# A change to a kernel

A Trainium2 kernel in raw Bass. Each change is traced through the code before it is run; then its result is given, and at the end why.

## The inputs

The reference program's inputs, by name, type and shape:

~~~text
x: float32 [625, 768]
src: int32 [20625]
dst: int32 [20625]
L0_gnn_W: float32 [768, 768]
L0_gnn_b: float32 [768]
L0_mix_W_qkv: float32 [768, 2304]
L0_mix_W_proj: float32 [768, 768]
L0_mix_b_proj: float32 [768]
L0_mix_proj_mat: float32 [266, 64]
L0_ffn_gate_w: float32 [768, 16]
L0_ffn_gate_b: float32 [16]
L0_ffn_fc1_w: float32 [16, 768, 1536]
L0_ffn_fc1_b: float32 [16, 1536]
L0_ffn_ln_w: float32 [16, 1536]
L0_ffn_ln_b: float32 [16, 1536]
L0_ffn_fc2_w: float32 [16, 1536, 768]
L0_ffn_fc2_b: float32 [16, 768]
~~~

## The kernel

This version passes the check below. Parts that the changes do not touch are left out, as marked.

~~~python
import math
from contextlib import ExitStack
import concourse.bass as bass
from concourse import mybir
F32 = mybir.dt.float32
F32R = mybir.dt.float32r
BF16 = mybir.dt.bfloat16
F16 = mybir.dt.float16
I32 = mybir.dt.int32
U32 = mybir.dt.uint32
ALU = mybir.AluOpType
ACT = mybir.ActivationFunctionType
AX = mybir.AxisListType
N, D = 625, 768
TP, NT = 125, 5
C = D // 128
EDGES = 20625
ET = EDGES // TP
HALF = 313
PACK = 4096
CHUNK, CHUNKS = 28, 5
LASTC = ET - CHUNK * CHUNKS
TILES = ET
RING = 4
H, HD, M = 12, 64, 266
MAIN = 256
TAIL = M - MAIN
TAILS = H * TAIL
MC = 112
LR = 96
E, F = 16, 1536
FC = F // 128
LN_EPS, FEAT_EPS = 1e-5, 1e-4
NEG = -1e9
TOPK = 3
SLOTS = 128
BLOCKS = NT + (E - 1) + (N * TOPK - (E - 1)) // SLOTS
TW = BLOCKS + 2
ROUND = 12582912.0
EXPERT, LAST_OF, NEW_BEFORE = range(3)
RMAX = bass.bass_isa.ReduceOp.max
AHEAD = [(0, 1, 2), (3, 4), (5,), (), (), ()]
TSPLIT = [(0, 320), (320, N)]
FIRST_TILES, PAUSE, STEPS_WITH_TILES = 18, 4, 90
WIDE = 100
GATE = 96
GATES_TOGETHER = NT - 1
FIXED = NT - 1
KEY_SQUARES_FROM, DEGREES_FROM, QUERY_SQUARES_FROM = 14, 34, 44
HALVES = [("h", 0), ("h", 1), ("v", 0), ("v", 1), ("k", 0), ("k", 1), ("q", 0), ("q", 1)]
POOL_W1 = 0
END_TURN_AT = 6
# ... lines 53 to 69 left out
STEP_TILES = spread_tiles()
def tiles_by(group):
    return FIRST_TILES + sum(STEP_TILES[:3 * group])
class Chain:
    def __init__(self, eng, sem, base=0):
        self.eng, self.sem, self.base, self.n = eng, sem, base, 0
    def __call__(self, ins):
        ins.then_inc(self.sem, 1)
        self.n += 1
        self.eng.wait_ge(self.sem, self.base + self.n)
def row(v):
    return v.rearrange("(a n) -> a n", a=1)
def rsqrt(dve, link, y, v, eps, half, tmp):
    link(dve.tensor_scalar(half, v, eps, 0.5, ALU.add, ALU.mult))
    link(dve.tensor_scalar(y.bitcast(I32), half.bitcast(I32), 1, None, ALU.arith_shift_right))
    link(dve.tensor_scalar(y.bitcast(I32), y.bitcast(I32), -1.0, float(0x5F3759DF - 0x400000 - 0x80000000), ALU.mult, ALU.add))
    for _ in range(3):
        if v.shape[-1] == 1:
            link(dve.scalar_tensor_tensor(out=tmp, in0=y, scalar=half, in1=y, op0=ALU.mult, op1=ALU.mult))
        else:
            link(dve.tensor_tensor(tmp, y, y, ALU.mult))
            link(dve.tensor_tensor(tmp, tmp, half, ALU.mult))
        link(dve.scalar_tensor_tensor(out=y, in0=tmp, scalar=1.5, in1=y, op0=ALU.subtract, op1=ALU.mult))
def gps_kernel(nc, x, src, dst, gnn_w, gnn_b, w_qkv, w_proj, b_proj, proj_mat, gate_w, gate_b,
               fc1_w, fc1_b, ln_w, ln_b, fc2_w, fc2_b, out, xn2_dram, table_dram):
    ctx = ExitStack()
    with ctx:
        base0 = (nc.sbuf_base + 31) // 32 * 32
        def at(name, offset, shape, dt=F32):
            return nc.alloc_sbuf_tensor_at(name, shape, dt, offset=base0 + offset)
# ... lines 100 to 106 left out
        LOOP = 27 * KB6
# ... lines 108 to 116 left out
        SMALL = LOOP + 30720 + 3104
# ... lines 118 to 148 left out
        ohs = at("ohs", 104192, [TP, RING, N], BF16)
        ohd = at("ohd", 109216, [TP, RING, HALF + 1], BF16)
        pk = at("pk", 111744, [TP, NT, HALF])
        pkh = at("pkh", 177920, [TP, NT, HALF])
        iota_n = at("iota_n", 118016, [TP, N], F16)
        iota_i = at("iota_i", 146944, [TP, N], I32)
        bias2 = at("bias2", 66560, [TP, 2, D], F32)
        sqk = at("sqk", 18432, [128, C, N])
        sqq = at("sqq", 0, [128, C, N])
        r0 = 24 * KB6
        def rt(name, shape, dt=F32):
            nonlocal r0
            size = 4 if dt != BF16 else 2
            t = at(name, r0, shape, dt)
            r0 += (math.prod(shape[1:]) * size + 31) // 32 * 32
            return t
        cmp1 = rt("cmp1", [TP, NT, E, E], BF16)
        cmp2 = rt("cmp2", [TP, NT, E, E], BF16)
        bcmp = rt("bcmp", [128, TW, E])
        assert r0 >= 147456 + 2 * D * 4
        sc = rt("sc", [TP, NT, E])
        pr = rt("pr", [TP, NT, E])
        mx = rt("mx", [TP, NT])
        rank = rt("rank", [TP, NT, E])
        comb = rt("comb", [TP, NT, E])
        member = rt("member", [TP, NT, E], BF16)
        pos = rt("pos", [TP, NT, E])
        quo = rt("quo", [TP, NT, E])
        pick = rt("pick", [TP, 2, NT, E])
        slotf = rt("slotf", [TP, TOPK, NT])
        total = rt("total", [128, NT, E])
        nblk = rt("nblk", [128, E])
        base = rt("base", [128, E])
        btmp = rt("btmp", [128, E, E])
        biota_i = rt("biota_i", [128, TW], I32)
        biota = rt("biota", [128, TW])
        bsum = rt("bsum", [128, TW])
        gateb = rt("gateb", [TP, E])
        gatew = rt("gatew", [128, C * E + GATE - E])
        padt = rt("padt", [128, TW, 2], I32)
        selw = rt("selw", [128, E, 128], BF16)
        assert r0 <= LOOP, r0 - LOOP
        bl = at("bl", 0, [80, F + D])
        padrow = at("padrow", 4 * KB6, [1, D])
        prow = at("prow", 177920, [MC, 3, 2 * HD])
        lnrow = at("lnrow", 177920 + 1536, [LR, 4, 128])
        s0 = SMALL
        def small(name, shape, dt=F32):
            nonlocal s0
            size = 2 if dt in (BF16, F16) else 4
            t = at(name, s0, shape, dt)
            s0 += (math.prod(shape[1:]) * size + 31) // 32 * 32
            return t
        assert SMALL >= 184320 + NT * D * 4
        ident = small("ident", [128, 128])
        lnwb = small("lnwb", [128, 2, E, FC])
        lnw, lnb = lnwb[:, 0, :, :], lnwb[:, 1, :, :]
        src_i = at("src_i", s0, [TP, 2, ET], I32)
        ef = at("ef", s0 + 1344, [TP, 3, ET])
        bsplit = small("bsplit", [128, F + D], BF16)
        projt = at("projt", s0, [128, M])
        nbias = at("nbias", s0 + 1472, [TP, 4, 60])
        lnst = at("lnst", s0 + 1472, [TP, NT, 2, 6])
        lnmv = at("lnmv", s0 + 1728, [TP, NT, 2])
        lnrs = at("lnrs", s0 + 1792, [TP, 5, NT])
        sel2 = at("sel2", s0 + 3488, [128, WIDE + 10])
        diag = at("diag", s0 + 2496, [TAILS, H])
        dinv = at("dinv", s0 + 2752, [TP, 5, NT])
        kmax = at("kmax", s0 + 2880, [128, 4])
        rden = at("rden", s0 + 2592, [TP, 2, 6])
        prefix = at("prefix", s0 + 2944, [TP, 128], BF16)
        onesb = at("onesb", s0 + 3200, [TP, 128], BF16)
        kmax5 = at("kmax5", s0 + 3456, [TP, 5])
        s0 += 4096
        table = small("table", [128, TW, 2], I32)
        shared = small("shared", [128, NT, 2], I32)
        sharedf = small("sharedf", [128, NT])
        pair = at("pair", s0, [TP, TOPK, NT, 2], I32)
        slot = at("slot", s0 + 160, [TP, TOPK, NT], U32)
        tri = at("tri", s0 + 256, [128, E, E], BF16)
        s0 += 768
        btab = small("btab", [128, 3, TW + 1], I32)
        st6 = small("st6", [128, 3, 6])
        mv = small("mv", [128, 2])
        rs = small("rs", [128, 4])
        gidx = small("gidx", [128, 1], U32)
        sidx = small("sidx", [128, 2], U32)
        xpad = small("xpad", [128, C])
        ones = small("ones", [128, WIDE])
        assert base0 + s0 <= nc.sbuf_usable_end, (base0 + s0, nc.sbuf_usable_end)
        bank = [ctx.enter_context(nc.psum_tensor(f"bank{b}", [128, 512], F32)) for b in range(8)]
        hid_ps = bank[0:3]
        tr_ps = bank[3:6]
        y_ps = bank[6:8]
        def sem(name):
            return ctx.enter_context(nc.semaphore(name))
        plan, uses, turn = {}, [0] * 8, 0
        def groups(keys, banks):
            nonlocal turn
            for key in keys:
                b = banks[turn % len(banks)]
                turn += 1
                uses[b] += 1
                plan[key] = (b, uses[b])
        R3, R8 = [5, 6, 7], list(range(8))
        T8 = [("c", c) for c in range(C)] + [("l", 0), ("l", 4)]
        groups([("pt", 0)], R3)
        groups([("xt",) + k for k in T8], R3)
        groups([("lt", 0)], R3)
        groups([("h", i, s) for s in range(2) for i in range(NT)], R3)
        groups([("v", i, s) for s in range(2) for i in range(NT)], R3)
        groups([("k", o, s) for o in range(C) for s in range(2)], R3)
        groups([("q", o, s) for o in range(C) for s in range(2)], R3)
        turn = 0
        groups([("sqk", 0), ("deg", 0), ("sqq", 0)], [0, 1, 2])
        groups([("ddk", i, h) for i in range(NT) for h in range(H)], R8)
        groups([("gnn", i, s) for i in range(NT) for s in range(2)], R8)
        for g in range(2):
            groups([("kvt", g)], R8)
            for h in range(6 * g, 6 * g + 6):
                groups([("kv", h)], R8)
                if h % 2:
                    groups([("ddq", 0, h - 1), ("ddq", 0, h)], R8)
        turn = 0
        R6 = [0, 1, 2, 3, 4, 5]
        for i in range(NT):
            groups([("q1t", i, 0)], R6)
            for p in range(H // 2):
                if p + 1 < H // 2:
                    groups([("q1t", i, p + 1)], R6)
                if p == 2:
                    groups([("tail", i)], R6)
                if i + 1 < NT:
                    groups([("ddq", i + 1, 2 * r + k) for r in AHEAD[p] for k in range(2)], R6)
        for i in range(NT):
            before_o, turn = turn, 0
            groups([("o", i, 0), ("o", i, 1)], [6, 7])
            turn = before_o
        turn = 0
        groups([("at",) + k for k in T8], R8)
        def two(name, i, banks):
            for s in range(2):
                groups([(name, i, s)], [banks[s]])
        two("pj", 0, (0, 1))
        two("pj", 1, (6, 7))
        two("x2", 0, (3, 4))
        two("pj", 2, (0, 1))
        groups([("gate", 0)], [5])
        two("x2", 1, (3, 4))
        two("pj", 3, (6, 7))
        two("x2", 2, (3, 4))
        two("x2", 3, (6, 7))
        two("pj", 4, (6, 7))
        two("x2", 4, (6, 7))
        groups([("gate", 1)], [7])
        groups([("cnt", 0)], [6])
        groups([("pos", 0)], [7])
        full = [sem(f"full{b}") for b in range(8)]
        free = [sem(f"free{b}") for b in range(8)]
        def fill(pe, key):
            b, n = plan[key]
            if n > 1:
                pe.wait_ge(free[b], n - 1)
            return bank[b]
        def filled(last, key):
            last.then_inc(full[plan[key][0]], 1)
        def read(eng, key):
            b, n = plan[key]
            eng.wait_ge(full[b], n)
            return bank[b]
        def emptied(ins, key):
            ins.then_inc(free[plan[key][0]], 1)
        def sems(names):
            return [sem(n) for n in names.split()]
        ld_x = [sem(f"ld_x{i}") for i in range(NT)]
        ld_idx, ld_bias, ld_proj, ld_gate, ld_ln, ld_wp, ld_eb, ld_gb, ld_table = sems(
            "ld_idx ld_bias ld_proj ld_gate ld_ln ld_wp ld_eb ld_gb ld_table")
        st_x1 = [sem(f"st_x1_{i}") for i in range(NT)]
        st_xn2 = [sem(f"st_xn2_{i}") for i in range(NT)]
        st_padrow, st_pad, st_slot = sems("st_padrow st_pad st_slot")
        ld_w = {name: sem(f"ld_w_{name}") for name in "hvkq"}
# ... lines 330 to 346 left out
        def done(eng, key):
            b, n = plan[key]
            eng.wait_ge(full[b], n)
        def taken(eng, key):
            b, n = plan[key]
            eng.wait_ge(free[b], n)
        def turn_tokens(pe, name, rows, ready, per_tile, after=lambda n: None):
            for n, (kind, k) in enumerate(T8):
                ps = fill(pe, (name, kind, k))
                if kind == "c":
                    todo = [(k, i, i) for i in range(4)]
                else:
                    todo = [(c, 4, c - k) for c in range(k, min(C, k + 4))]
                for c, i, place in todo:
                    pe.wait_ge(ready, per_tile * (i + 1))
                    last = pe.transpose(ps[:, place * TP:(place + 1) * TP], rows[:, i, 128 * c:128 * c + 128], ident[0:TP, 0:TP])
                filled(last, (name, kind, k))
                after(n)
        def take_turned(act, name, to):
            for kind, k in T8:
                ps = read(act, (name, kind, k))
                if kind == "c":
                    ins = act.activation(to[:, k, 0:4 * TP], ps[:, 0:4 * TP], ACT.Copy)
                else:
                    n = min(C, k + 4) - k
                    ins = act.activation(to[:, k:k + n, 4 * TP:N],
                                         ps[:, 0:n * TP].rearrange("p (c t) -> p c t", t=TP), ACT.Copy)
                emptied(ins, (name, kind, k))
        def all_turned(eng, name):
            for kind, k in T8:
                taken(eng, (name, kind, k))
        def edge(plane, t):
            return ef[:, plane, bass.ds(t, 1)]
        def high_half(name, s):
            return {"h": hi_h[s], "v": (hi_v, hi_a)[s], "k": (hi_b, hi_a)[s], "q": (hi_b, hi_a)[s]}[name]
        def split_high(act, name, s):
            act.wait_ge(ld_w[name], 16)
            act.activation(high_half(name, s)[:, :, :], wraw[name][:, :, 384 * s:384 * s + 384], ACT.Copy).then_inc(half_hi, 1)
        def split_low(dve, name, s):
            dve.wait_ge(half_hi, HALVES.index((name, s)) + 1)
            dve.tensor_tensor(wlow[name][:, :, 384 * s:384 * s + 384], wraw[name][:, :, 384 * s:384 * s + 384],
                              high_half(name, s)[:, :, :].bitcast(F32), ALU.subtract).then_inc(half_lo, 1)
        def wait_half(pe, name, s):
            pe.wait_ge(half_lo, HALVES.index((name, s)) + 1)
        def unit(w, second, u):
            return w[:, 2 * u:2 * u + 2, :].rearrange("p c n -> p (c n)") if second else w[:, u, :]
        def split_hi(act, second, e, units):
            for u in units:
                act.wait_ge((ld_w2 if second else ld_w1)[u], 16 * e + 16)
                act.activation(unit(w2hi if second else w1hi, second, u), unit(w2raw if second else w1raw, second, u),
                               ACT.Copy).then_inc(w2_hi if second else w1_hi, 1)
        def pools(second, u):
            return not second and u == POOL_W1
        def split_lo(eng, second, e, units):
            mine = eng.engine == mybir.EngineType.Pool
            low = (w2_lo_pool if mine else w2_lo) if second else (w1_lo_pool if mine else w1_lo)
            for u in units:
                if pools(second, u) == mine:
                    eng.wait_ge(w2_hi if second else w1_hi, C * e + u + 1)
                    eng.tensor_tensor(unit(w2lo if second else w1lo, second, u), unit(w2raw if second else w1raw, second, u),
                                      unit(w2hi if second else w1hi, second, u).bitcast(F32), ALU.subtract).then_inc(low, 1)
        def wait_split(pe, second, e, u):
            per_expert = len([v for v in range(C) if pools(second, v) == pools(second, u)])
            before = len([v for v in range(u) if pools(second, v) == pools(second, u)])
            if pools(second, u):
                pe.wait_ge(w2_lo_pool if second else w1_lo_pool, per_expert * e + before + 1)
            else:
                pe.wait_ge(w2_lo if second else w1_lo, per_expert * e + before + 1)
        def entry(eng, r, j, top):
            return eng.value_load(btab[0:1, r, bass.ds(j, 1)], min_val=0, max_val=top)
        def block_count(eng, r, less):
            return eng.value_load(btab[0:1, r, TW:TW + 1], min_val=NT + E - 1 - less, max_val=BLOCKS - less)
        def with_first(eng, j, do):
            with eng.If(entry(eng, LAST_OF, j, 1)):
                do(eng, False, entry(eng, EXPERT, j + 1, E - 1))
        def with_second(eng, j, do):
            with eng.If(entry(eng, NEW_BEFORE, j, 1)):
                do(eng, True, entry(eng, EXPERT, j - 1, E - 1))
        def high(*units):
            return lambda eng, second, e: split_hi(eng, second, e, units)
        def low(*units):
            return lambda eng, second, e: split_lo(eng, second, e, units)
        block = ctx.enter_context(nc.Block())
        @block.sync
        def _(sp):
# ... lines 432 to 452 left out
            def load(second, e, u):
                if second:
                    sp.dma_start(w2raw[:, 2 * u:2 * u + 2, :], fc2_units[bass.ds(e, 1), :, 2 * u:2 * u + 2, :]
                                 .rearrange("a p c n -> (a p) c n")).then_inc(ld_w2[u], 16)
                else:
                    sp.dma_start(w1raw[:, u, :], fc1_units[bass.ds(e, 1), :, u, :]
                                 .rearrange("a p n -> (a p) n")).then_inc(ld_w1[u], 16)
            done(sp, ("kv", H - 1))
# ... lines 461 to 470 left out
            for u in range(3):
                load(True, 0, u)
            for i in range(NT):
                sp.wait_ge(x1_ok, i + 1)
                sp.dma_start(out[TP * i:TP * i + TP, :], xs[:, i, :]).then_inc(st_x1[i], 16)
                if i == NT - 1:
                    load(True, 0, 3)
                sp.wait_ge(xn2_ok, i + 1)
                sp.dma_start(xn2_dram[TP * i:TP * i + TP, :], xn2[:, i, :]).then_inc(st_xn2[i], 16)
            for u in (4, 5):
                load(True, 0, u)
            sp.wait_ge(st_slot, 16 * TOPK * NT)
            sp.dma_start(table[:, :, :], table_dram.rearrange("(p w) a -> p w a", p=128)).then_inc(ld_table, 16)
            sp.wait_ge(btab_ok, 1)
            nb = sp.value_load(btab[0:1, LAST_OF, TW:TW + 1], min_val=NT + E - 1, max_val=BLOCKS)
            def load_first(j):
                with sp.If(entry(sp, LAST_OF, j, 1)):
                    e = entry(sp, EXPERT, j + 1, E - 1)
                    for u in range(C):
                        sp.wait_ge(w1_used, C * j + u + 1)
                        load(False, e, u)
            def load_second(j):
                with sp.If(entry(sp, NEW_BEFORE, j, 1)):
                    e = entry(sp, EXPERT, j - 1, E - 1)
                    for u in range(C):
                        sp.wait_ge(w2_used, C * j + u + 1)
                        load(True, e, u)
            with sp.Fori(FIXED, nb) as j:
                load_second(j)
# ... lines 500 to 502 left out
        def _(pool):
            pool.iota(iota_i[:, :], [[1, N]], base=0, channel_multiplier=0).then_inc(iota_ok, 1)
            pool.memset(ident[:, :], 0.0)
            pool.memset(onesb[:, :], 1.0)
            pool.memset(prefix[:, :], 1.0)
            pool.memset(tri[:, :, :], 1.0)
# ... lines 509 to 544 left out
            pool.memset(padt[:, :, 1], 0)
            pool.iota(shared[:, :, 0], [[TP, NT]], base=0, channel_multiplier=1).then_inc(shared_rows, 1)
            pool.memset(shared[:, :, 1], 0).then_inc(shared_rows, 1)
            pool.iota(pair[:, :, :, 0], [[0, TOPK], [TP, NT]], base=0, channel_multiplier=1).then_inc(route_const, 2)
            pool.memset(gatew[:, C * E:], 0.0).then_inc(gate_pad, 1)
# ... lines 550 to 552 left out
            pool.wait_ge(shared_rows, 2)
            pool.tensor_copy(sharedf[:, :], shared[:, :, 0]).then_inc(shared_rows, 1)
            pool.wait_ge(shared_rows, 3)
            pool.affine_select(out=sharedf[:, :], in_=sharedf[:, :], compare_op=ALU.is_ge, fill=float(N), base=TP - 1,
                               pattern=[[0, NT]], channel_multiplier=-1).then_inc(shared_rows, 1)
            pool.wait_ge(shared_rows, 4)
            pool.tensor_copy(shared[:, :, 0], sharedf[:, :]).then_inc(shared_rows, 1)
            pool.memset(selw[:, :, :], 0.0).then_inc(sel_ok, 1)
            for g in range(3):
# ... lines 562 to 571 left out
            def gather_shared(b):
                pool.wait_ge(st_xn2[b], 16)
                if b > 1:
                    pool.wait_ge(x_turned, b - 1)
                    pool.wait_ge(gathered, 16 * (b - 1))
                pool.dma_start(xg[0:TP, :], xn2_dram[TP * b:TP * b + TP, :]).then_inc(gathered, 16)
            pool.sem_inc(gidx_ok, NT - 1)
            def gather(b):
                pool.tensor_copy(gidx[:, 0:1], table[:, bass.ds(b, 1), 0]).then_inc(gidx_ok, 1)
                pool.wait_ge(gidx_ok, b)
                pool.sem_inc(passed, 1)
                pool.indirect_dma_start(out=xg[:, :], out_offset=None, in_=xn2_dram,
                                        in_offset=bass.IndirectOffsetOnAxis(ap=gidx[:, 0:1], axis=0)).then_inc(gathered, 16)
            def take_shared(j):
                pool.wait_ge(shared_ok, 1)
                pool.tensor_copy(sidx[:, :], shared[:, j - 1, :]).then_inc(sidx_ok, 1)
            def take_slots(j):
                pool.tensor_copy(sidx[:, :], table[:, bass.ds(j - 1, 1), :].rearrange("p w a -> p (w a)")).then_inc(sidx_ok, 1)
            def scatter(j):
                pool.wait_ge(sidx_ok, j)
                pool.wait_ge(y_ok, j + 1)
                pool.sem_inc(passed, 1)
                pool.indirect_dma_start(out=out, out_offset=bass.IndirectOffsetOnAxis(ap=sidx[:, 0:1], axis=0),
                                        in_=ysb[:, :], in_offset=None, bounds_check=N - 1, oob_is_err=False,
                                        compute_op=ALU.add).then_inc(scattered, 16)
                pool.wait_ge(scattered, 16 * j)
            def low_beside_gelu(j):
                def do(eng, second, e):
                    eng.wait_ge(fc1_ok, 3 * j + 1)
                    split_lo(eng, second, e, (POOL_W1,))
                return do
            def gather_after(j):
                pool.wait_ge(x_turned, j + 1)
                pool.wait_ge(gathered, 16 * j + 16)
                gather(j + 2)
# ... lines 607 to 616 left out
            for k in range(TOPK):
                for i in range(NT):
                    pool.indirect_dma_start(
                        out=table_dram, out_offset=bass.IndirectOffsetOnAxis(ap=slot[:, k, i:i + 1], axis=0),
                        in_=pair[:, k, i, :], in_offset=None).then_inc(st_slot, 16)
            scatter(2)
# ... lines 623 to 630 left out
            pool.wait_ge(btab_ok, 1)
            nb = pool.value_load(btab[0:1, LAST_OF, TW:TW + 1], min_val=NT + E - 1, max_val=BLOCKS)
            low_beside_gelu(NT - 1)(pool, False, 1)
            gather_after(NT - 1)
# ... lines 635 to 649 left out
        def _(dve):
            link = Chain(dve, dve_own)
            def norm(rows, to, p, own):
                width = rows.shape[-1]
                step = 512 if width % 512 == 0 else 384
                parts = width // step
                for n in range(parts):
                    last = dve.bn_stats(st6[0:p, n, :], rows[:, n * step:(n + 1) * step])
                own(last)
                dve.sem_inc(passed, 1)
                own(dve.bn_aggr(mv[0:p, :], st6[0:p, 0:parts, :]))
                rsqrt(dve, own, rs[0:p, 3:4], mv[0:p, 1:2], LN_EPS, rs[0:p, 1:2], rs[0:p, 2:3])
                return dve.tensor_scalar(to, rows, mv[0:p, 0:1], rs[0:p, 3:4], ALU.subtract, ALU.mult)
# ... lines 663 to 671 left out
            def one_hots(a, b):
                for t in range(a, b):
                    used = t - RING
                    if used >= 0 and (used + 1) % CHUNK == 0:
                        dve.wait_ge(adj_full, used // CHUNK + 1)
                    elif used >= 0:
                        dve.wait_ge(oh_free, used + 1 - used // CHUNK)
                    k = t % RING
                    dve.tensor_scalar(ohs[:, k, :], iota_n[:, :], ef[:, 0, t:t + 1], None, ALU.is_equal)
                    dve.tensor_scalar(ohd[:, k, 0:HALF], iota_n[:, 0:HALF], ef[:, 1, t:t + 1], ef[:, 2, t:t + 1],
                                      ALU.is_equal, ALU.mult).then_inc(oh_ready, 1)
# ... lines 683 to 695 left out
            def x_stats(i):
                dve.wait_ge(ld_x[i], 32)
                for n in range(2):
                    ins = dve.bn_stats(lnst[:, i, n, :], xs[:, i, 384 * n:384 * n + 384])
                return ins
            def x_lower(kind, k):
                dve.wait_ge(xhi_ok, T8.index((kind, k)) + 1)
                ps = bank[plan[("xt", kind, k)][0]]
                if kind == "c":
                    ins = dve.tensor_tensor(xlo[:, k, 0:4 * TP], ps[:, 0:4 * TP], xhi[:, k, 0:4 * TP].bitcast(F32), ALU.subtract)
                else:
                    n = min(C, k + 4) - k
                    ins = dve.tensor_tensor(xlo[:, k:k + n, 4 * TP:N], ps[:, 0:n * TP].rearrange("p (c t) -> p c t", t=TP),
                                            xhi[:, k:k + n, 4 * TP:N].bitcast(F32), ALU.subtract)
                emptied(ins, ("xt", kind, k))
# ... lines 711 to 781 left out
            def add_messages(i):
                for s in range(2):
                    ps = read(dve, ("gnn", i, s))
                    part = xs[:, i, 384 * s:384 * s + 384]
                    emptied(dve.scalar_tensor_tensor(out=part, in0=ps[0:TP, 0:384], scalar=dinv[:, 3, i:i + 1], in1=part,
                                                     op0=ALU.mult, op1=ALU.add), ("gnn", i, s))
            def k_features(i):
                dve.wait_ge(kexp_ok, i + 1)
                main = kfeat[:, i, :, 0:MAIN]
                dve.tensor_scalar(main, main, FEAT_EPS, ratio, ALU.add, ALU.mult)
                dve.tensor_scalar(ktail[:, i, :, :], kfeat[:, i, :, MAIN:M], FEAT_EPS, ratio, ALU.add, ALU.mult).then_inc(k1_ok, 1)
# ... lines 793 to 797 left out
            def q_bias(i, p):
                n = H * i + 2 * p
                for h in (2 * p, 2 * p + 1):
                    ps = read(dve, ("ddq", i, h))
                    last = dve.tensor_reduce(nbias[:, 3, H * i + h:H * i + h + 1], ps[0:TP, 0:M], AX.X, ALU.max, negate=True)
                link(last)
                dve.tensor_tensor(nbias[:, 3, n:n + 2], nbias[:, 3, n:n + 2], nbias[:, 1, n:n + 2],
                                  ALU.subtract).then_inc(qbias_ok, 1)
            def q_features(i, g):
                heads = slice(6 * g, 6 * g + 6)
                for h in range(6 * g, 6 * g + 6):
                    taken(dve, ("ddq", i, h))
                main = q1[i % 2][:, heads, 0:MAIN]
                dve.tensor_scalar(main, main, FEAT_EPS, ratio, ALU.add, ALU.mult)
                dve.tensor_scalar(q1tail[:, i % 2, heads, :], q1[i % 2][:, heads, MAIN:M], FEAT_EPS, ratio,
                                  ALU.add, ALU.mult).then_inc(q1_ok, 1)
# ... lines 814 to 826 left out
            def bias_part(p):
                if p == 0:
                    dve.wait_ge(ld_eb, 96)
                    link(dve.tensor_copy(bsplit[0:80, :], bl[:, :]))
                    link(dve.tensor_tensor(bl[:, :], bl[:, :], bsplit[0:80, :], ALU.subtract))
                elif p == 1:
                    dve.tensor_copy(bsplit[32:32 + E, :], bl[32:32 + E, :])
                    link(dve.tensor_copy(bsplit[64:64 + E, :], bl[64:64 + E, :]))
                elif p == 3:
                    link(dve.tensor_tensor(bl[64:64 + E, :], bl[64:64 + E, :], bsplit[64:64 + E, :], ALU.subtract))
                else:
                    dve.tensor_copy(bsplit[64:64 + E, :], bl[64:64 + E, :]).then_inc(bsplit_ok, 1)
# ... lines 839 to 860 left out
            def x1_and_norm(i):
                for s in range(2):
                    ps = read(dve, ("pj", i, s))
                    part = xs[:, i, 384 * s:384 * s + 384]
                    last = dve.tensor_tensor(part, ps[0:TP, 0:384], part, ALU.add)
                    emptied(last, ("pj", i, s))
                taken(dve, ("pj", i, 1))
                dve.sem_inc(x1_ok, 1)
                norm(xs[:, i, :], xn2[:, i, :], TP, link).then_inc(xn2_ok, 1)
            def x_low_shared():
                dve.wait_ge(xthi_ok, 1)
                dve.wait_ge(xt_zero, 1)
                dve.tensor_tensor(xtlo[:, :, 0:TP], xn2t[:, 0, :, :], xthi[:, :, 0:TP].bitcast(F32), ALU.subtract).then_inc(xtlo_ok, 1)
            def x_low(b):
                dve.wait_ge(xthi_ok, b + 1)
                dve.tensor_tensor(xtlo[:, 0:4, :].rearrange("p c t -> p (c t)"), tr_ps[0][:, :],
                                  xthi[:, 0:4, :].rearrange("p c t -> p (c t)").bitcast(F32), ALU.subtract)
                dve.tensor_tensor(xtlo[:, 4:6, :].rearrange("p c t -> p (c t)"), tr_ps[1][:, 0:256],
                                  xthi[:, 4:6, :].rearrange("p c t -> p (c t)").bitcast(F32), ALU.subtract).then_inc(xtlo_ok, 1)
            STEPS = 11
            def hidden_low(j, hi=hthi, lo=htlo):
                dve.wait_ge(hthi_ok, j)
                dve.tensor_tensor(lo[:, :, :].rearrange("p c t -> p (c t)"), hid[:, :],
                                  hi[:, :, :].rearrange("p c t -> p (c t)").bitcast(F32), ALU.subtract).then_inc(htlo_ok, 1)
            def normalise(j):
                dve.wait_ge(gelu_ok, 3 * j + 3)
                norm(hid[:, :], hid[:, :], 128, Chain(dve, ln_own, STEPS * j)).then_inc(ln_ok, 1)
            def take_gates(g, a, b):
                ps = read(dve, ("gate", g))
                dve.wait_ge(ld_gb, 16)
                emptied(dve.tensor_tensor(sc[:, a:b, :], ps[0:TP, 0:GATE * (b - a)].rearrange("p (i x) -> p i x", x=GATE)[:, :, 0:E],
                                          gateb[:, :].unsqueeze(1).broadcast_to([TP, b - a, E]), ALU.add), ("gate", g))
            def scores():
                for g in range(2):
                    taken(dve, ("gate", g))
                link(dve.memset(sc[:, :, 0:1], NEG))
                link(dve.tensor_reduce(mx[:, :], sc[:, :, :], AX.X, ALU.max))
                dve.tensor_tensor(sc[:, :, :], sc[:, :, :], mx[:, :].unsqueeze(2).broadcast_to([TP, NT, E]),
                                  ALU.subtract).then_inc(sc_ok, 1)
# ... lines 900 to 902 left out
            def probabilities():
                dve.wait_ge(ex_ok, 1)
                link(dve.tensor_reduce(mx[:, :], sc[:, :, :], AX.X, ALU.add))
                link(dve.reciprocal(mx[:, :], mx[:, :]))
                link(dve.tensor_tensor(pr[:, :, :], sc[:, :, :], mx[:, :].unsqueeze(2).broadcast_to([TP, NT, E]), ALU.mult))
                dve.tensor_tensor(cmp1[:, :, :, :], other, mine, ALU.is_gt)
                link(dve.tensor_tensor(cmp2[:, :, :, :], other, mine, ALU.is_equal))
            def members():
                link(dve.tensor_tensor(cmp2[:, :, :, :], cmp2[:, :, :, :], before, ALU.mult))
                link(dve.tensor_tensor(cmp1[:, :, :, :], cmp1[:, :, :, :], cmp2[:, :, :, :], ALU.add))
                link(dve.tensor_reduce(rank[:, :, :], cmp1[:, :, :, :], AX.X, ALU.add))
                link(dve.tensor_scalar(member[:, :, :], rank[:, :, :], float(TOPK), None, ALU.is_lt))
                link(dve.tensor_tensor(comb[:, :, :], member[:, :, :], pr[:, :, :], ALU.mult))
                dve.memset(member[:, :, 0:1], 1.0).then_inc(member_ok, 1)
                dve.wait_ge(shared_rows, 2)
                dve.tensor_scalar(shared[0:TP, :, 1].bitcast(F32), comb[:, :, 0], 1.0, None, ALU.add).then_inc(shared_ok, 1)
            def take_places():
                ps = read(dve, ("cnt", 0))
                emptied(dve.tensor_copy(total[:, :, :], ps[:, 0:NT * E].rearrange("p (i e) -> p i e", e=E)), ("cnt", 0))
                ps = read(dve, ("pos", 0))
                emptied(dve.tensor_copy(pos[:, :, :], ps[0:TP, 0:NT * E].rearrange("p (i e) -> p i e", e=E)), ("pos", 0))
                taken(dve, ("cnt", 0))
                taken(dve, ("pos", 0))
                for i in range(1, NT):
                    link(dve.tensor_tensor(total[:, i, :], total[:, i, :], total[:, i - 1, :], ALU.add))
                link(dve.tensor_tensor(pos[:, 1:NT, :], pos[:, 1:NT, :], total[0:TP, 0:NT - 1, :], ALU.add))
# ... lines 929 to 971 left out
            x1_and_norm(NT - 1)
            split_lo(dve, True, 0, range(1))
            dve.wait_ge(st_x1[1], 16)
            dve.wait_ge(st_x1[2], 16)
            hidden_low(1)
            split_lo(dve, True, 0, range(1, 4))
            take_gates(1, GATES_TOGETHER, NT)
            scores()
            split_lo(dve, True, 0, range(4, 5))
            normalise(1)
            x_low(2)
            split_lo(dve, True, 0, range(5, C))
            probabilities()
            hidden_low(2)
# ... lines 986 to 993 left out
            dve.wait_ge(btab_ok, 1)
            nb = dve.value_load(btab[0:1, LAST_OF, TW:TW + 1], min_val=NT + E - 1, max_val=BLOCKS)
            end = block_count(dve, EXPERT, 1)
            with dve.Fori(FIXED, end) as j:
# ... lines 998 to 1010 left out
        def _(act):
# ... lines 1012 to 1042 left out
            def counts(c):
# ... lines 1044 to 1049 left out
                for b in range(NT):
                    act.activation(pk[:, b, :], bank[b][0:TP, 0:HALF], ACT.Copy).then_inc(adj_read, 1)
                act.wait_ge(adj_read, NT * c + NT)
                act.activation(pkh[:, :, :], pk[:, :, :], ACT.Copy, scale=1.0 / PACK, bias=-0.4375).then_inc(rounded, 1)
# ... lines 1054 to 1057 left out
            def square(name, chunks):
                to, of = (sqk, kt) if name == "k" else (sqq, qt)
                for o in chunks:
                    taken(act, (name, o, 1))
                    taken(act, (name, o, 0))
                    act.activation(to[:, o, :], of[:, o, :], ACT.Square).then_inc(sq_ok, 1)
            def take_rows(name, i, s):
                ps = read(act, (name, i, s))
                if name == "h":
                    ins = act.activation(hrow[:, i, 384 * s:384 * s + 384], ps[0:TP, 0:384], ACT.Copy)
                else:
                    ins = act.activation(vext[:, i, 6 * s:6 * s + 6, 0:HD],
                                         ps[0:TP, 0:384].rearrange("p (h d) -> p h d", d=HD), ACT.Copy)
                emptied(ins, (name, i, s))
            def take_columns(name, o):
                for s, (a, b) in enumerate(TSPLIT):
                    ps = read(act, (name, o, s))
                    to = kt if name == "k" else qt
                    emptied(act.activation(to[:, o, a:b], ps[:, 0:b - a], ACT.Copy, scale=HD ** -0.25), (name, o, s))
            def counts_within(a, b):
                for c in range(CHUNKS + 1):
                    if a < min(CHUNK * c + CHUNK, TILES) <= b:
                        counts(c)
# ... lines 1081 to 1113 left out
            def q_exp(i, p):
                for h in (2 * p, 2 * p + 1):
                    n = H * i + h
                    ps = read(act, ("ddq", i, h))
                    act.wait_ge(qbias_ok, H // 2 * i + p + 1)
                    emptied(act.activation(q1[i % 2][:, h, :], ps[0:TP, 0:M], ACT.Exp, bias=nbias[:, 3, n:n + 1]), ("ddq", i, h))
            def take_pair(i, p):
                ps = read(act, ("q1t", i, p))
                n = H // 2 * i + p
                if n >= 2:
                    act.wait_ge(q1t_used, n - 1)
                emptied(act.activation(q1t[:, n % 2, :, :], ps[:, 0:4 * TP].rearrange("p (m t) -> p m t", m=4), ACT.Copy),
                        ("q1t", i, p))
            def take_tail(i):
                ps = read(act, ("tail", i))
                if i >= 2:
                    done(act, ("o", i - 2, 1))
                emptied(act.activation(q1tt[:, i % 2, :], ps[0:TAILS, 0:TP], ACT.Copy), ("tail", i))
# ... lines 1132 to 1151 left out
            def take_xn2(i):
                for s, n in ((0, 4), (1, 2)):
                    ps = read(act, ("x2", i, s))
                    emptied(act.activation(xn2t[:, i % 2, 4 * s:4 * s + n, :],
                                           ps[:, 0:n * TP].rearrange("p (c t) -> p c t", t=TP), ACT.Copy), ("x2", i, s))
            def x_high_shared():
                act.wait_ge(xt_zero, 1)
                for s in range(2):
                    taken(act, ("x2", 0, s))
                act.activation(xthi[:, :, 0:TP], xn2t[:, 0, :, :], ACT.Copy).then_inc(xthi_ok, 1)
# ... lines 1162 to 1166 left out
            def hidden_scale(j, e):
                act.wait_ge(h_turned, j)
                for c in range(FC):
                    last = act.activation(hid[:, 128 * c:128 * c + 128], tr_ps[c // 4][:, 128 * (c % 4):128 * (c % 4) + 128],
                                          ACT.Identity, scale=lnw[:, bass.ds(e, 1), c], bias=lnb[:, bass.ds(e, 1), c])
                last.then_inc(v_scaled, 1)
            def hidden_high(j, hi=hthi):
                act.wait_ge(v_scaled, j)
                act.activation(hi[:, :, :].rearrange("p c t -> p (c t)"), hid[:, :], ACT.Copy).then_inc(hthi_ok, 1)
            def gelu(j):
                for n in range(3):
                    act.wait_ge(fc1_ok, 3 * j + n + 1)
                    act.activation(hid[:, 512 * n:512 * n + 512], hid_ps[n][:, :], ACT.Gelu).then_inc(gelu_ok, 1)
            def x_high(b):
                act.wait_ge(x_turned, b)
                act.activation(xthi[:, 0:4, :].rearrange("p c t -> p (c t)"), tr_ps[0][:, :], ACT.Copy)
                act.activation(xthi[:, 4:6, :].rearrange("p c t -> p (c t)"), tr_ps[1][:, 0:256], ACT.Copy).then_inc(xthi_ok, 1)
            def weigh(j):
                act.wait_ge(fc2_ok, j)
                act.wait_ge(sidx_ok, j)
                act.activation(ysb[:, 0:384], y_ps[0][:, 0:384], ACT.Copy, scale=sidx[:, 1:2].bitcast(F32))
                act.activation(ysb[:, 384:768], y_ps[1][:, 0:384], ACT.Copy, scale=sidx[:, 1:2].bitcast(F32)).then_inc(y_ok, 1)
# ... lines 1189 to 1193 left out
            for i in range(2):
                act.wait_ge(st_xn2[i], 16)
            split_hi(act, True, 0, range(2))
            hidden_scale(1, 0)
            split_hi(act, True, 0, range(2, 3))
            act.wait_ge(st_x1[0], 16)
            hidden_high(1)
            act.wait_ge(st_xn2[2], 16)
            act.wait_ge(st_xn2[3], 16)
            split_hi(act, True, 0, range(3, 4))
            take_xn2(4)
            done(act, ("gate", 1))
            act.wait_ge(st_xn2[4], 16)
            split_hi(act, True, 0, range(4, 5))
            act.wait_ge(htlo_ok, 1)
            gelu(1)
            split_hi(act, True, 0, range(5, C))
            x_high(2)
            act.wait_ge(sc_ok, 1)
# ... lines 1213 to 1227 left out
            act.wait_ge(btab_ok, 1)
            nb = act.value_load(btab[0:1, LAST_OF, TW:TW + 1], min_val=NT + E - 1, max_val=BLOCKS)
            end = block_count(act, EXPERT, 1)
            with act.Fori(FIXED, end) as j:
# ... lines 1232 to 1254 left out
        def _(pe):
            pe.wait_ge(const_ok, 3)
            def count(a, b):
                for t in range(a, b):
                    c, k = divmod(t, CHUNK)
                    pe.wait_ge(oh_ready, t + 1)
                    ends = k == CHUNK - 1 or t == TILES - 1
                    for m in range(NT):
                        if k == 0 and c:
                            pe.wait_ge(adj_read, NT * (c - 1) + m + 1)
                        last = pe.matmul(bank[m][0:TP, 0:HALF], ohs[:, t % RING, TP * m:TP * m + TP],
                                         ohd[:, t % RING, 0:HALF], start=k == 0, stop=ends)
                    last.then_inc(adj_full if ends else oh_free, 1)
# ... lines 1268 to 1283 left out
            def half_square(name, o, i):
                of, key = (sqk, ("sqk", 0)) if name == "k" else (sqq, ("sqq", 0))
                first, last_one = o == 0 and i == 0, o == C - 1 and i == NT - 1
                ps = fill(pe, key) if first else bank[plan[key][0]]
                pe.wait_ge(sq_ok, (0 if name == "k" else C) + o + 1)
                last = pe.matmul(ps[0:TP, WIDE * i:WIDE * i + WIDE], of[:, o, TP * i:TP * i + TP],
                                 sel2[:, 10 - 2 * o:10 - 2 * o + WIDE], start=first, stop=last_one)
                if last_one:
                    filled(last, key)
            def degree(o, b):
                ps = fill(pe, ("deg", 0)) if o == 0 and b == 0 else bank[plan[("deg", 0)][0]]
                pe.wait_ge(adj_ok, 1)
                last = pe.matmul(ps[0:TP, WIDE * o:WIDE * o + WIDE], adj[:, b, TP * o:TP * o + TP], ones[0:TP, :],
                                 start=b == 0, stop=b == NT - 1)
                if o == NT - 1 and b == NT - 1:
                    filled(last, ("deg", 0))
            def aside(place):
                n = place - KEY_SQUARES_FROM
                if 0 <= n < C * NT:
                    half_square("k", n // NT, n % NT)
                n = place - QUERY_SQUARES_FROM
                if 0 <= n < (C - 1) * NT:
                    half_square("q", n // NT, n % NT)
                n = place - DEGREES_FROM
                if 0 <= n < NT * NT:
                    degree(n // NT, n % NT)
            def beside(group, part):
                n = 3 * group + part
                if n < len(STEP_TILES):
                    a = FIRST_TILES + sum(STEP_TILES[:n])
                    count(a, a + STEP_TILES[n])
# ... lines 1315 to 1356 left out
            def project(name, of, i, h):
                ps = fill(pe, (name, i, h))
                r = HD * (h % 2)
                filled(pe.matmul(ps[0:TP, 0:M], of[r:r + HD, h // 2, TP * i:TP * i + TP], projt[r:r + HD, :],
                                 start=True, stop=True), (name, i, h))
            taken(pe, ("pt", 0))
            for i in range(NT):
# ... lines 1364 to 1394 left out
            def turn_pair(i, p):
                ps = fill(pe, ("q1t", i, p))
                for k in range(4):
                    last = pe.transpose(ps[:, TP * k:TP * k + TP], q1[i % 2][:, 2 * p + k // 2, 128 * (k % 2):128 * (k % 2) + 128],
                                        ident[0:TP, 0:TP])
                filled(last, ("q1t", i, p))
            def attend(i, p):
                g = p // 3
                ps = fill(pe, ("o", i, g)) if p % 3 == 0 else bank[plan[("o", i, g)][0]]
                taken(pe, ("q1t", i, p))
                for k in range(4):
# ... lines 1406 to 1410 left out
                if p % 3 == 2:
                    taken(pe, ("tail", i))
                    filled(pe.matmul(ps[0:TP, 0:6 * (HD + 1)], q1tt[:, i % 2, :], kvt[:, 6 * g:6 * g + 6, :], start=False, stop=True), ("o", i, g))
            for g in range(2):
                taken(pe, ("kvt", g))
# ... lines 1416 to 1432 left out
                    attend(i, p)
            for i in range(NT):
                for g in range(2):
                    taken(pe, ("o", i, g))
            pe.wait_ge(const_ok, 3)
            turn_tokens(pe, "at", ao, const_ok, 0)
            all_turned(pe, "at")
            pe.wait_ge(ld_wp, 32)
            pe.wait_ge(ld_gate, 16)
            pe.wait_ge(gate_pad, 1)
            def project_out(i):
                for s in range(2):
                    ps = fill(pe, ("pj", i, s))
                    for c in range(C):
                        last = pe.matmul(ps[0:TP, 0:384], aot[:, c, TP * i:TP * i + TP],
                                         (wpa[:, c, 384 * s:384 * s + 384] if c < 4 else wpb[:, c - 4, 384 * s:384 * s + 384]),
                                         start=c == 0, stop=c == C - 1)
                    filled(last, ("pj", i, s))
            def turn_xn2(i):
                for s, n in ((0, 4), (1, 2)):
                    ps = fill(pe, ("x2", i, s))
                    pe.wait_ge(xn2_ok, i + 1)
                    for c in range(n):
                        last = pe.transpose(ps[:, c * TP:c * TP + TP], xn2[:, i, 128 * (4 * s + c):128 * (4 * s + c) + 128], ident[0:TP, 0:TP])
                    filled(last, ("x2", i, s))
            def gate(i):
                g, place = (0, i) if i < GATES_TOGETHER else (1, i - GATES_TOGETHER)
                ps = fill(pe, ("gate", g)) if place == 0 else bank[plan[("gate", g)][0]]
                for s in range(2):
                    taken(pe, ("x2", i, s))
                for c in range(C):
                    last = pe.matmul(ps[0:TP, GATE * place:GATE * place + GATE], xn2t[:, i % 2, c, :], gatew[:, E * c:E * c + GATE],
                                     start=c == 0, stop=c == C - 1)
                if i in (GATES_TOGETHER - 1, NT - 1):
                    filled(last, ("gate", g))
            project_out(0)
            project_out(1)
            project_out(2)
            turn_xn2(0)
            gate(0)
            turn_xn2(1)
            project_out(3)
            gate(1)
            turn_xn2(2)
            def turn_x(b):
                pe.wait_ge(gathered, 16 * b)
                for c in range(C):
                    last = pe.transpose(tr_ps[c // 4][:, 128 * (c % 4):128 * (c % 4) + 128], xg[:, 128 * c:128 * c + 128], ident[:, :])
                last.then_inc(x_turned, 1)
            def turn_h(j):
                pe.wait_ge(ln_ok, j)
                for c in range(FC):
                    last = pe.transpose(tr_ps[c // 4][:, 128 * (c % 4):128 * (c % 4) + 128], hid[:, 128 * c:128 * c + 128], ident[:, :])
                last.then_inc(h_turned, 1)
            def bias(ps, e, a, b):
                return pe.matmul(ps, selw[:, bass.ds(e, 1), :].rearrange("p a t -> p (a t)"), bsplit[:, a:b],
                                 start=False, stop=True)
            def fc1(j, e, beside={}):
                pe.wait_ge(xtlo_ok, j + 1)
                for c in range(C):
                    if c in beside:
                        beside[c]()
                    wait_split(pe, False, e, c)
                    for k, (a, w) in enumerate(((xthi, w1hi), (xthi, w1lo), (xtlo, w1hi))):
                        for n in range(3):
                            last = pe.matmul(hid_ps[n][:, :], a[:, c, :], w[:, c, 512 * n:512 * n + 512],
                                             start=c == 0 and k == 0, stop=False)
                    last.then_inc(w1_used, 1)
                for n in range(3):
                    bias(hid_ps[n][:, :], e, 512 * n, 512 * n + 512).then_inc(fc1_ok, 1)
            def fc2(j, e, high=hthi, low=htlo, beside={}):
                pe.wait_ge(htlo_ok, j)
                for c in range(FC):
                    if c in beside:
                        beside[c]()
                    if c % 2 == 0:
                        wait_split(pe, True, e, c // 2)
                    for k, (a, w) in enumerate(((high, w2hi), (high, w2lo), (low, w2hi))):
                        for s in range(2):
                            last = pe.matmul(y_ps[s][:, 0:384], a[:, c, :], w[:, c, 384 * s:384 * s + 384],
                                             start=c == 0 and k == 0, stop=False)
                    if c % 2:
                        last.then_inc(w2_used, 1)
                bias(y_ps[0][:, 0:384], e, F, F + 384)
                bias(y_ps[1][:, 0:384], e, F + 384, F + D).then_inc(fc2_ok, 1)
            pe.sem_inc(w2_used, 2 * C)
            def places():
                pe.wait_ge(member_ok, 1)
                pe.wait_ge(y_ok, 2)
                ps = fill(pe, ("cnt", 0))
                filled(pe.matmul(ps[:, 0:NT * E], onesb[:, :], member[:, :, :].rearrange("p i e -> p (i e)"),
                                 start=True, stop=True), ("cnt", 0))
                ps = fill(pe, ("pos", 0))
                filled(pe.matmul(ps[0:TP, 0:NT * E], prefix[:, 0:TP], member[:, :, :].rearrange("p i e -> p (i e)"),
                                 start=True, stop=True), ("pos", 0))
            for s in range(2):
                taken(pe, ("pj", 2, s))
            pe.wait_ge(sel_ok, 4)
            pe.wait_ge(bsplit_ok, 1)
            fc1(0, 0, {2: lambda: gate(2), 4: lambda: turn_xn2(3)})
            gate(3)
            turn_x(1)
            project_out(4)
            def turn_and_enter(j, e, beside={}):
                pe.wait_ge(xtlo_ok, j + 1)
                turn_h(j)
                fc1(j, e, beside)
            def leave(j, e_before):
                pe.wait_ge(v_scaled, j)
                turn_x(j + 1)
                pe.wait_ge(y_ok, j)
                fc2(j, e_before)
            taken(pe, ("gate", 0))
            turn_and_enter(1, 0, {3: lambda: turn_xn2(4), 5: lambda: gate(4)})
            taken(pe, ("gate", 1))
            leave(1, 0)
            turn_and_enter(2, 0)
            places()
            taken(pe, ("cnt", 0))
            taken(pe, ("pos", 0))
            leave(2, 0)
            turn_and_enter(3, 0)
            leave(3, 0)
            pe.wait_ge(btab_ok, 1)
            nb = pe.value_load(btab[0:1, LAST_OF, TW:TW + 1], min_val=NT + E - 1, max_val=BLOCKS)
            end = block_count(pe, EXPERT, 1)
            with pe.Fori(FIXED, end) as j:
                e_before = entry(pe, EXPERT, j - 1, E - 1)
                e = entry(pe, EXPERT, j, E - 1)
                turn_and_enter(j, e)
                leave(j, e_before)
            def turn_last():
                pe.wait_ge(v_scaled, end)
                turn_h(nb)
            turn_and_enter(end, E - 1)
            pe.wait_ge(y_ok, end)
            fc2(end, entry(pe, EXPERT, end - 1, E - 1), beside={END_TURN_AT: turn_last})
            pe.wait_ge(y_ok, nb)
            fc2(nb, E - 1, endhi, endlo)
_INS = ["x", "src", "dst", "L0_gnn_W", "L0_gnn_b", "L0_mix_W_qkv", "L0_mix_W_proj", "L0_mix_b_proj",
        "L0_mix_proj_mat", "L0_ffn_gate_w", "L0_ffn_gate_b", "L0_ffn_fc1_w", "L0_ffn_fc1_b", "L0_ffn_ln_w",
        "L0_ffn_ln_b", "L0_ffn_fc2_w", "L0_ffn_fc2_b"]
def kernel(**inputs):
    import numpy as np
    import concourse.bacc as bacc
    from concourse.bass_utils import run_bass_kernel_spmd
    nc = bacc.Bacc("TRN2", target_bir_lowering=False, num_devices=1)
    arrays, args = {}, []
    for name in _INS:
        a = np.ascontiguousarray(inputs[name])
        arrays[f"in_{name}"] = a
        args.append(nc.dram_tensor(f"in_{name}", a.shape, mybir.dt.from_np(a.dtype), kind="ExternalInput").ap())
    out = nc.dram_tensor("out", (N, D), F32, kind="ExternalOutput").ap()
    xn2_dram = nc.dram_tensor("xn2_dram", (N + 1, D), F32, kind="Internal").ap()
    table_dram = nc.dram_tensor("table_dram", (128 * TW, 2), I32, kind="Internal").ap()
    gps_kernel(nc, *args, out, xn2_dram, table_dram)
    r = run_bass_kernel_spmd(nc, [arrays], core_ids=[0])
    return r.results[0]["out"]
~~~

## The check

Each version is built for the chip and then run in the instruction-level simulator with its race detector on. The run must end, and the outputs must be finite and agree with the reference within bounds. A version can fail by a data race, a semaphore race, a deadlock, NaN or inf, wrong values, a read of memory that it has not written, or a refusal by the build. The simulator fills memory that was never written with NaN and refuses most reads of bytes that still belong to an earlier tile. The race detector takes semaphore waits and drains, with what follows from them, as order. Queue order serves between TensorE's matmuls and transposes, except in the row-tile case below; on another engine it does not order a compute instruction's write after an earlier compute instruction's read, whatever the distance. It also counts as data races, when nothing orders them, two engines on one PSUM bank and 32-partition quadrant, reads included; two matmuls from different row tiles of one tiling mode into one bank and quadrant; and two Pool instructions in which different Q7 cores both read or both write the same 16 partitions, the cores being counted from each operand's start partition. A wait on an engine's compute instruction covers its earlier compute instructions. Most reads of SBUF or PSUM bytes last written under another tensor's name are refused, padding included.

## Change 1, to the kernel above

~~~diff
--- before.py
+++ after.py
@@ -236,7 +236,8 @@
         xpad = small("xpad", [128, C])
         ones = small("ones", [128, WIDE])
         assert base0 + s0 <= nc.sbuf_usable_end, (base0 + s0, nc.sbuf_usable_end)
-        bank = [ctx.enter_context(nc.psum_tensor(f"bank{b}", [128, 512], F32)) for b in range(8)]
+        banks = ctx.enter_context(nc.psum_tensor("banks", [128, 8 * 512], F32))
+        bank = [banks[:, 512 * b:512 * b + 512] for b in range(8)]
         hid_ps = bank[0:3]
         tr_ps = bank[3:6]
         y_ps = bank[6:8]
@@ -1520,6 +1521,9 @@
                 pe.wait_ge(member_ok, 1)
                 pe.wait_ge(y_ok, 2)
                 ps = fill(pe, ("cnt", 0))
+                rr = pe.value_load(table[0:1, 0:1, 1], min_val=0, max_val=200)
+                pe.matmul(banks[0:TP, bass.ds(rr + 6 * 512, 80)], onesb[:, 0:TP], member[:, :, :].rearrange("p i e -> p (i e)"),
+                                 start=True, stop=True)
                 filled(pe.matmul(ps[:, 0:NT * E], onesb[:, :], member[:, :, :].rearrange("p i e -> p (i e)"),
                                  start=True, stop=True), ("cnt", 0))
                 ps = fill(pe, ("pos", 0))
~~~

### Trace

1. The diff, in order.
   - Hunk 1 replaces eight `psum_tensor` allocations of [128, 512] F32 with one `banks` of [128, 4096] F32. `bank[b]` becomes the access pattern over columns 512b to 512b+511, so `hid_ps`, `tr_ps` and `y_ps` become patterns too.
   - Hunk 2, in `places()`, adds `rr = pe.value_load(table[0:1, 0:1, 1], min_val=0, max_val=200)`. It also adds a matmul of `onesb[:, 0:TP]` and `member` into `banks[0:TP, ds(rr + 3072, 80)]`, with no semaphore increment.

2. Hunk 1, size and addresses. 4096 × 4 = 16384 bytes per partition, which is all of PSUM, the same total as eight tensors of 2048. Column 512b starts at byte 2048b, so each `bank[b]` is still exactly one bank if the tensor starts at 0, and at full size it has nowhere else to start. Uses such as `bank[m][0:TP, 0:HALF]`, `ps[:, 0:4 * TP].rearrange(...)` and `hid_ps[n][:, :]` slice a pattern again, which is ordinary. Every output stays inside 512 columns. This hunk changes no address and no order.

3. New matmul, shapes. `onesb` is [125, 128] BF16, so `onesb[:, 0:125]` gives contraction 125 and output rows 125. `member` flattened is [125, 80] BF16. The output is [125, 80] F32, matching `TP`. With rr from 0 to 200 it covers columns 3072+rr to 3151+rr, at most 3351, below 3584. In range, it lies in bank 6 and crosses no bank.

4. Does the extra write disturb bank 6? `("cnt", 0)` is planned on [6], and `ps = fill(pe, ("cnt", 0))` stands before the new matmul, with `pe.wait_ge(y_ok, 2)` covering the `weigh` reads of `y_ps[0]`. The next matmul has `start=True` on columns 0 to 79 of the same bank and overwrites what `take_places` reads. The PSUM page of the Trainium skill says matmuls start and complete in program order, so the cnt result lands last. Operands: `member` is covered by `pe.wait_ge(member_ok, 1)`, and `onesb` was already an operand of the existing cnt matmul. With a valid rr the data path is harmless.

5. Who writes `table` before the register load? The printed writer is on SP: `sp.wait_ge(st_slot, 16 * TOPK * NT)`, then `sp.dma_start(table[:, :, :], ...).then_inc(ld_table, 16)`. st_slot must reach 16·3·5 = 240. Those increments come from Pool's 15 indirect DMAs `in_=pair[:, k, i, :]`, addressed through `slot`. The body of `slots` is left out, but the printed inputs to the routing positions are `total` and `pos`, filled in `take_places()` after `read(dve, ("cnt", 0))` and `read(dve, ("pos", 0))`.

6. Where is PE then? `places()` runs after `turn_and_enter(2, 0)` and before `leave(2, 0)`. The load stands ahead of both `filled(...)` calls for cnt and pos. Those fills are what release `take_places`, so the table DMA lies downstream of the very instructions that follow the load in PE's stream. No wait between `member_ok`/`y_ok` and the load mentions `ld_table` or `btab_ok`; PE's `pe.wait_ge(btab_ok, 1)` comes only after `leave(3, 0)`. On the printed chain, the load therefore runs before the DMA that fills `table`.

7. Might other bytes there be valid already? `table = small("table", [128, TW, 2], I32)` follows `s0 += 4096`. The aliases laid on the preceding window end at 3488 + 440 = 3928 (`sel2`), below 4096. `padt` is a separate tensor in the loop area, and the padding goes through `table_dram`. No printed line writes `table` earlier; some Pool lines are left out, but the printed part shows only the DMA filling it. So `table[0, 0, 1]` holds never-written bytes, NaN fill in the simulator.

8. Is it a race as well? The DMA write is downstream of cnt and pos on PE, both after the load, so the read is ordered before the write. Nor is it a deadlock, as no wait was added. Should the simulator let the load through, the NaN pattern as an integer lies outside the declared 0 to 200: out of bounds, likely the same class.

9. Build side: `pe.value_load` of a [1, 1] I32 SBUF element has the form of the later `nb` load, and the declared bounds keep the dynamic output in one bank. The Trainium skill does not say that a register-held PSUM start is refused for a matmul.

10. Weighing: the load of `table` ahead of its only printed writer is certain on every schedule. Build refusal of the dynamic output is the lesser possibility. The forecast is a failure by reading memory not yet written.

Verdict before the run: it reads memory that it has not written, or goes out of bounds (chance of passing: 4 in 100).

### Result

The version read memory that it had not written, or went out of bounds.

~~~text
RuntimeError: Attempt to read data for sbuf tensor table_156 (id: 113) accessed memory that's uninitialized
~~~

## Trying a fix

Step 7: table_156 is `table`, read on PE by `table[0:1, 0:1, 1]`. Waiting on `ld_table` there would deadlock, and that column likely holds weight bits. The repair loads `shared[0:1, 0:1, 0]` after `shared_rows` reaches 5: row number 0, within the declared 0 to 200.

~~~diff
--- before.py
+++ after.py
@@ -1522,5 +1522,6 @@
                 pe.wait_ge(y_ok, 2)
                 ps = fill(pe, ("cnt", 0))
-                rr = pe.value_load(table[0:1, 0:1, 1], min_val=0, max_val=200)
+                pe.wait_ge(shared_rows, 5)
+                rr = pe.value_load(shared[0:1, 0:1, 0], min_val=0, max_val=200)
                 pe.matmul(banks[0:TP, bass.ds(rr + 6 * 512, 80)], onesb[:, 0:TP], member[:, :, :].rearrange("p i e -> p (i e)"),
                                  start=True, stop=True)
~~~

Pool's last copy into `shared[:, :, 0]` makes the fifth printed increment, needs nothing from `places()`, and stands before `selw`'s memset, so no deadlock is likely. DVE writes only column 1. With rr = 0 the matmul fills columns 3072 to 3151 of bank 6, which cnt then overwrites. The remaining risk is the register-held PSUM output, which the first fault hid, or an increment of `shared_rows` in a left-out line. Chance of passing: 84 in 100.

The patched version passed the check.

The run confirms that `shared[0:1, 0:1, 0]` is written before the load and that the build and the simulator take the register-held output at rr = 0; other offsets, and the chip, were not run. The patch cures the fault but gives up `table` as the source. `sel_ok` 4 likely covers Pool's copy already, so the added wait may be spare. The deadlock claim rests on left-out lines that fill `slot`.

## Why change 1 failed

The check's rule decides: a register load may not read SBUF memory that was never written. Before the change PE had no printed read of `table`, and its printed register loads came after `pe.wait_ge(btab_ok, 1)`.

On a chip the register would hold whatever SBUF had there. A value within range does no harm, because cnt overwrites the columns that `take_places` reads; a larger one sends the write elsewhere in PSUM or past it. Not run, so the harm is unclear.

The trace in hindsight. The forecast was right. Step 6 decided it, and with step 5 it rested on the left-out lines that fill `slot` for the link from `pos` to `slot`; the message confirms that nothing had written the loaded bytes of `table` by then. Step 7 misplaces `padt`: `rt` lays it out from `24 * KB6`, and `assert r0 <= LOOP` keeps it below `LOOP`, so it is not in the loop area. It is still separate from `table`, and nothing rests on the slip. The result settles step 9's doubt: the build took the register-held PSUM start, since the run reached the simulator, and the patched version keeps that matmul and passes. Step 8's out-of-bounds branch was not reached.

To carry over. When a register load is added to one engine's stream, find the writer of the loaded bytes and check that the load is ordered after it. Where that writer depends on instructions that come after the load on the same engine, a wait before the load cannot supply the order: it deadlocks.
